# A change to a kernel

A Trainium2 kernel in Tile for eight cores. Each change is traced through the code before it is run; then its result is given, and at the end why.

## The reference

~~~python
import numpy as np
import jax
import jax.numpy as jnp
def _softmax(x, axis=-1):
    return jax.nn.softmax(x, axis=axis)
def _gelu(x):
    return jax.nn.gelu(x, approximate=True)
def _silu(x):
    return jax.nn.silu(x)
def _sigmoid(x):
    return jax.nn.sigmoid(x)
def _layernorm(x, axis=-1, eps=1e-5):
    m = jnp.mean(x, axis=axis, keepdims=True)
    v = jnp.var(x, axis=axis, keepdims=True)
    return (x - m) / jnp.sqrt(v + eps)
def _scatter_add(tgt, idx, src, axis=0):
    return tgt.at[idx].add(src)
def _segment_sum(src, seg, n):
    return jax.ops.segment_sum(src, seg, n)
kernel_name = 'mk_conv_seq_d1_conv_nchw256_3f3193'
def setup_float32(seed: int = 0):
    np.random.seed(seed)
    _w = jnp.asarray
    def _rec_inputs():
        import jax
        import jax.numpy as jnp
        _gk = jax.random.key(0)
        x = -0.0002023 + 1 * jax.random.normal(jax.random.fold_in(_gk, 1), (32, 256, 28, 28), jnp.float32)
        return x
    x = _rec_inputs()
    def _L0_conv_setup():
        import jax, jax.numpy as jnp
        import numpy as np
        KH = KW = 9
        PAD = KH // 2
        NUM_LEVELS = 2
        ANG_LEVELS = 6
        FACBASE = 2
        NBINS = NUM_LEVELS * ANG_LEVELS
        BH, BW = (4, 3)
        EPS = 1e-05
        DN = ('NCHW', 'OIHW', 'NCHW')
        def _logpolar_masks():
            masks = np.zeros((NBINS, 1, KH, KW), np.float32)
            cy, cx = (KH // 2, KW // 2)
            two_pi = 2.0 * np.pi
            for i in range(KH):
                for j in range(KW):
                    dy, dx = (i - cy, j - cx)
                    r = np.hypot(dy, dx)
                    if r < 1.0:
                        continue
                    lev = int(np.floor(np.log(r) / np.log(FACBASE)))
                    lev = min(max(lev, 0), NUM_LEVELS - 1)
                    th = np.arctan2(dy, dx) % two_pi
                    ang = min(int(th / (two_pi / ANG_LEVELS)), ANG_LEVELS - 1)
                    masks[lev * ANG_LEVELS + ang, 0, i, j] = 1.0
            cnt = masks.sum(axis=(1, 2, 3), keepdims=True)
            return masks / np.maximum(cnt, 1.0)
        _MASKS = _logpolar_masks()
        def log_pooling(x):
            B, C, H, W = x.shape
            k = jnp.asarray(_MASKS, dtype=x.dtype)
            y = jax.lax.conv_general_dilated(x.reshape(B * C, 1, H, W), k, (1, 1), [(PAD, PAD), (PAD, PAD)], dimension_numbers=DN)
            y = y.reshape(B, C, BH, BW, H, W)
            y = y.transpose(0, 1, 4, 2, 5, 3)
            return y.reshape(B, C, BH * H, BW * W)
        key = jax.random.key(0)
        ks = jax.random.split(key, 4)
        B, C, H, W = (32, 256, 28, 28)
        return {'x': jax.random.normal(ks[0], (B, C, H, W), jnp.float32), 'w_conv1': jax.random.normal(ks[1], (C, C, BH, BW), jnp.float32) * 0.02, 'w_center': jax.random.normal(ks[2], (C, C, 1, 1), jnp.float32) * 0.05, 'b_center': jax.random.normal(ks[3], (C,), jnp.float32) * 0.01, 'gamma': jnp.ones((C,), jnp.float32), 'beta': jnp.zeros((C,), jnp.float32)}
    _L0_conv_all = _L0_conv_setup()
    _L0_conv_in = {k: v for k, v in _L0_conv_all.items() if k in ('w_conv1', 'w_center', 'b_center', 'gamma', 'beta', )}
    del _L0_conv_all
    return {
        "x": x,
        "L0_conv_w_conv1": _L0_conv_in["w_conv1"],
        "L0_conv_w_center": _L0_conv_in["w_center"],
        "L0_conv_b_center": _L0_conv_in["b_center"],
        "L0_conv_gamma": _L0_conv_in["gamma"],
        "L0_conv_beta": _L0_conv_in["beta"],
    }
def reference_float32(x, L0_conv_w_conv1, L0_conv_w_center, L0_conv_b_center, L0_conv_gamma, L0_conv_beta):
    import jax
    import jax.numpy as jnp
    def _L0_conv_ref(x, w_conv1, w_center, b_center, gamma, beta):
        import jax, jax.numpy as jnp
        import numpy as np
        KH = KW = 9
        PAD = KH // 2
        NUM_LEVELS = 2
        ANG_LEVELS = 6
        FACBASE = 2
        NBINS = NUM_LEVELS * ANG_LEVELS
        BH, BW = (4, 3)
        EPS = 1e-05
        DN = ('NCHW', 'OIHW', 'NCHW')
        def _logpolar_masks():
            masks = np.zeros((NBINS, 1, KH, KW), np.float32)
            cy, cx = (KH // 2, KW // 2)
            two_pi = 2.0 * np.pi
            for i in range(KH):
                for j in range(KW):
                    dy, dx = (i - cy, j - cx)
                    r = np.hypot(dy, dx)
                    if r < 1.0:
                        continue
                    lev = int(np.floor(np.log(r) / np.log(FACBASE)))
                    lev = min(max(lev, 0), NUM_LEVELS - 1)
                    th = np.arctan2(dy, dx) % two_pi
                    ang = min(int(th / (two_pi / ANG_LEVELS)), ANG_LEVELS - 1)
                    masks[lev * ANG_LEVELS + ang, 0, i, j] = 1.0
            cnt = masks.sum(axis=(1, 2, 3), keepdims=True)
            return masks / np.maximum(cnt, 1.0)
        _MASKS = _logpolar_masks()
        def log_pooling(x):
            B, C, H, W = x.shape
            k = jnp.asarray(_MASKS, dtype=x.dtype)
            y = jax.lax.conv_general_dilated(x.reshape(B * C, 1, H, W), k, (1, 1), [(PAD, PAD), (PAD, PAD)], dimension_numbers=DN)
            y = y.reshape(B, C, BH, BW, H, W)
            y = y.transpose(0, 1, 4, 2, 5, 3)
            return y.reshape(B, C, BH * H, BW * W)
        xp = log_pooling(x)
        out = jax.lax.conv_general_dilated(xp, w_conv1, (BH, BW), 'VALID', dimension_numbers=DN)
        out = out + jax.lax.conv_general_dilated(x, w_center, (1, 1), 'VALID', dimension_numbers=DN)
        out = out + b_center[None, :, None, None]
        mean = out.mean(axis=(0, 2, 3), keepdims=True)
        var = out.var(axis=(0, 2, 3), keepdims=True)
        out = (out - mean) * jax.lax.rsqrt(var + EPS)
        out = out * gamma[None, :, None, None] + beta[None, :, None, None]
        return jax.nn.relu(out + x)
    def _gn(v, G=32, eps=1e-5):
        B_, C_, H_, W_ = v.shape
        g = v.reshape(B_, G, C_ // G, H_, W_)
        m = jnp.mean(g, axis=(2, 3, 4), keepdims=True)
        s = jnp.var(g, axis=(2, 3, 4), keepdims=True)
        return ((g - m) / jnp.sqrt(s + eps)).reshape(v.shape)
    def _ln_c(v, eps=1e-6):
        m = jnp.mean(v, axis=1, keepdims=True)
        s = jnp.var(v, axis=1, keepdims=True)
        return (v - m) / jnp.sqrt(s + eps)
    def _ln_t(v, eps=1e-5):
        m = jnp.mean(v, axis=-1, keepdims=True)
        s = jnp.var(v, axis=-1, keepdims=True)
        return (v - m) / jnp.sqrt(s + eps)
    def _to_tokens(v):
        B_, C_, H_, W_ = v.shape
        return v.reshape(B_, C_, H_ * W_).transpose(0, 2, 1)
    def _from_tokens(t, like):
        B_, C_, H_, W_ = like.shape
        return t.transpose(0, 2, 1).reshape(B_, C_, H_, W_)
    x = _L0_conv_ref(x, L0_conv_w_conv1, L0_conv_w_center, L0_conv_b_center, L0_conv_gamma, L0_conv_beta)
    return x
_drawn_inputs = setup_float32
def setup_float32(seed=0):
    import zlib
    import numpy as np
    out = dict(_drawn_inputs(seed))
    spreads = {'L0_conv_gamma': (1.0, 0.2), 'L0_conv_beta': (0.0, 0.1)}
    factors = {}
    for name, (base, spread) in spreads.items():
        noise = np.random.default_rng([zlib.crc32(name.encode()), seed]).standard_normal(out[name].shape)
        drawn = base * np.exp(spread * noise) if base else spread * noise
        out[name] = jnp.asarray(drawn.astype(out[name].dtype))
    for name, factor in factors.items():
        out[name] = (out[name] * factor).astype(out[name].dtype)
    return out
def setup_inputs():
    return {k: jnp.asarray(v).astype(jnp.bfloat16) for k, v in setup_float32(0).items()}
def reference(**inputs):
    out = reference_float32(**{k: v.astype(jnp.float32) for k, v in inputs.items()})
    return jax.tree.map(lambda v: v.astype(jnp.bfloat16), out)
~~~

## The kernel

This version passes the check below.

~~~python
import ml_dtypes
import numpy as np
from concourse import mybir, bass
from concourse.libnrt import PhysicalAddress
from concourse.replica_groups import get_dma_mask_from_physical, logical_to_physical_core_id
BF = mybir.dt.bfloat16
F32 = mybir.dt.float32
ALU = mybir.AluOpType
ACTF = mybir.ActivationFunctionType
ENG = mybir.EngineType
EPS = 1e-5
NI = 4
HW = 784
def input_shard_spec():
    return {"x": (("core_a", "core_b", "hbm"), None, None, None)}
TAPS = [(-1, 1.0), (1, 1.0), (2, 1.0), (4, 1.0), (5, 1.0), (0, 1 / 2), (3, 1 / 2),
        (7, 1 / 11), (10, 1 / 11), (8, 1 / 11), (11, 1 / 11), (6, 1 / 14), (9, 1 / 14)]
VALID = [(0, 28, 0, 28), (0, 27, 0, 28), (0, 27, 1, 28), (1, 28, 0, 28), (1, 28, 0, 27),
         (0, 28, 0, 27), (0, 28, 1, 28),
         (0, 26, 0, 28), (2, 28, 0, 28), (0, 27, 2, 28), (1, 28, 0, 26), (0, 28, 0, 26), (0, 28, 2, 28)]
SHIFT = [(0, 0), (1, 0), (1, -1), (-1, 0), (-1, 1)]
WBATCH = [(0, 1), (1, 5), (5, 7), (7, 11), (11, 13)]
ORDER = [0, 1, 2, 3, 4, 5, 6, 7, 8, 9, 10, 11, 12]
GROUPS = [(0, 128, 1), (128, 64, 2), (192, 32, 4), (224, 32, 4)]
def kernel(tc, ins, outs):
    nc = tc.nc
    x = ins["x"].rearrange("i c h w -> c i (h w)")
    w1 = ins["L0_conv_w_conv1"]
    wc = ins["L0_conv_w_center"]
    out = outs[0].rearrange("i c h w -> i c (h w)")
    ident_np = np.eye(128, dtype=np.float32)
    sel_np = np.zeros((128, 3, 128), np.float32)
    p = np.arange(128)
    for k, (m, wgt) in enumerate([(128, 1 / 8), (64, 1 / 16), (32, 1 / 32)]):
        sel_np[:, k, :] = ((p[:, None] % m) == (p[None, :] % m)) * wgt
    ident_d = nc.inline_tensor(ident_np.astype(ml_dtypes.bfloat16))
    sel_d = nc.inline_tensor(sel_np.reshape(128, 384))
    with (
        tc.sbuf_pool(name="sb", bufs=1) as pool,
        tc.sbuf_pool(name="rot", bufs=2) as rot,
        tc.psum_pool(name="ps", bufs=1) as pp,
        tc.tile_pool(name="dr", bufs=1, space=bass.MemoryType.DRAM) as dpool,
    ):
        xc = [pool.tile([128, 2, HW], BF, name=f"xc{i}") for i in range(NI)]
        v2 = [pool.tile([128, 2, 29, 28], BF, name=f"v2_{i}") for i in range(NI)]
        S = [[pool.tile([128, 2, VALID[t][1] - VALID[t][0], VALID[t][3] - VALID[t][2]], BF, name=f"s{t}_{i}")
              for i in range(NI)] for t in (7, 9, 11)]
        b32 = [pool.tile([128, 2, 33, 32], BF, name=f"b32_{i}") for i in range(NI)]
        b33 = [pool.tile([128, 2, 30, 32], BF, name=f"b33_{i}") for i in range(NI)]
        b34 = [pool.tile([128, 2, 31, 32], BF, name=f"b34_{i}") for i in range(NI)]
        h2s = [pool.tile([128, 2, 36, 32], BF, name=f"h2_{k}") for k in range(2)]
        h5s = [pool.tile([128, 2, 36, 32], BF, name=f"h5_{k}") for k in range(2)]
        h3 = pool.tile([128, 2, 36, 32], BF, name="h3")
        wraw = [[pool.tile([128, 128, 12], BF, name=f"wraw{ct}", tag=f"wraw{ct}") for ct in range(2)] for o in range(2)]
        wcr = pool.tile([128, 2, 256], BF, name="wcr")
        wt = [[pool.tile([128, 2 * (b - a), 128], BF, name=f"wt{o}_{a}") for (a, b) in WBATCH] for o in range(2)]
        ident = pool.tile([128, 128], BF, name="ident")
        sel = pool.tile([128, 3, 128], F32, name="sel")
        warm = pool.tile([128, 512], BF, name="warm")
        ones8 = pool.tile([8, 1], F32, name="ones8")
        eps_t = pool.tile([128, 1], F32, name="eps_t")
        convA = pool.tile([128, NI, HW], BF, name="convA")
        prm = pool.tile([3, 256], BF, name="prm")
        prmx = pool.tile([3, 4, 128], BF, name="prmx")
        par = pool.tile([128, 4, 3], F32, name="par")
        ys = [pool.tile([128, n, HW], BF, name=f"y{g}") for g, n in enumerate((4, 2, 1, 1))]
        res = [None] + [pool.tile([128, n, HW], BF, name=f"res{g}") for g, n in ((1, 2), (2, 1), (3, 1))]
        rs = [pool.tile([8, 256], F32, name=f"rs{g}") for g in range(4)]
        recv = [dpool.tile([8, 128, 4 // GROUPS[g][2], HW], BF, name=f"recv{g}") for g in range(4)]
        def load_x(eng, i):
            eng.dma_start(out=xc[i][:], in_=x[:, i, :].rearrange("(k p) f -> p k f", p=128))
        nc.sync.dma_start(out=ident[:], in_=nc_const(nc, ident_d))
        load_x(nc.sync, 0)
        nc.scalar.dma_start(out=wcr[:], in_=wc.rearrange("(o p) c h w -> p o (c h w)", p=128))
        w1r = w1.rearrange("o c h w -> o c (h w)")
        for ct in range(2):
            nc.sync.dma_start(out=wraw[0][ct][:], in_=w1r[0:128, ct * 128:ct * 128 + 128, :])
        for i in range(1, NI):
            load_x(nc.sync, i)
        for i in (2, 3):
            nc.sync.dma_start(out=v2[i][:, :, 0:28, :].rearrange("p k r c -> p k (r c)"),
                              in_=x[:, i, :].rearrange("(k p) f -> p k f", p=128))
        for ct in range(2):
            nc.sync.dma_start(out=wraw[1][ct][:], in_=w1r[128:256, ct * 128:ct * 128 + 128, :])
        for k, nm in enumerate(("gamma", "beta", "b_center")):
            nc.sync.dma_start(out=prm[k:k + 1, :], in_=ins["L0_conv_" + nm].rearrange("(a c) -> a c", a=1))
        nc.sync.dma_start(out=sel[:].rearrange("p a b -> p (a b)"), in_=nc_const(nc, sel_d))
        for pr in range(2):
            nc.sync.dma_start(out=res[1][:, pr, :], in_=ins["x"][2 * pr:2 * pr + 2, 128:192].rearrange("i c h w -> i c (h w)"))
        for g in (2, 3):
            c0 = GROUPS[g][0]
            nc.sync.dma_start(out=res[g][:, 0, :], in_=ins["x"][:, c0:c0 + 32].rearrange("i c h w -> i c (h w)"))
        nc.vector.memset(warm[:], 0.0)
        nc.vector.memset(ones8[:], 1.0)
        nc.vector.memset(eps_t[:], EPS)
        for k in range(2):
            nc.vector.memset(h2s[k][:], 0.0)
        nc.vector.memset(h3[:, :, 3:4, 0:30], 0.0)
        nc.vector.memset(h3[:, :, 32:34, 0:30], 0.0)
        def borders(i):
            if i < 2:
                nc.gpsimd.memset(h5s[i][:, :, 2:4, :], 0.0)
                nc.gpsimd.memset(h5s[i][:, :, 32:34, :], 0.0)
                nc.gpsimd.memset(h5s[i][:, :, 4:32, 28:32], 0.0)
            nc.gpsimd.memset(b32[i][:, :, 0:2, :], 0.0)
            nc.gpsimd.memset(b32[i][:, :, 31:33, :], 0.0)
            nc.gpsimd.memset(b32[i][:, :, 2:31, 30:32], 0.0)
            nc.gpsimd.memset(b33[i][:, :, :, 30:32], 0.0)
            nc.gpsimd.memset(b34[i][:, :, :, 30:32], 0.0)
        def prep_weights(o):
            for bi, (a, b) in enumerate(WBATCH):
                pt = pp.tile([128, 1024], BF, name="wps", tag="conv", bufs=7)
                n = 0
                for t in range(a, b):
                    for ct in range(2):
                        bn = TAPS[t][0]
                        src = wcr[:, o, ct * 128:ct * 128 + 128] if bn < 0 else wraw[o][ct][:, :, bn]
                        nc.tensor.transpose(pt[:, n * 128:n * 128 + 128], src, ident[:])
                        n += 1
                nc.scalar.activation(wt[o][bi][:].rearrange("p a b -> p (a b)"), pt[:, 0:n * 128], ACTF.Copy, scale=TAPS[a][1])
        def wblk(o, t, ct, c0, n):
            for bi, (a, b) in enumerate(WBATCH):
                if a <= t < b:
                    return wt[o][bi][:, 2 * (t - a) + ct, c0:c0 + n]
        def add(o_, a_, b_):
            nc.vector.tensor_tensor(o_, a_, b_, ALU.add)
        def rows(t):
            return t.rearrange("p k (r c) -> p k r c", c=28)
        def flat(t, a, n):
            return t.rearrange("p k r c -> p k (r c)")[:, :, a:a + n]
        def pair_rows(i):
            src = rows(xc[i][:])
            if i < 2:
                nc.gpsimd.tensor_tensor(v2[i][:, :, 1:28, :], src[:, :, 0:27, :], src[:, :, 1:28, :], ALU.add)
                nc.gpsimd.tensor_copy(v2[i][:, :, 0:29:28, :], src[:, :, 0:28:27, :])
            else:
                nc.gpsimd.dma_start(out=flat(v2[i][:], 28, 756), in_=xc[i][:, :, 0:756], accum_op=ALU.add)
                nc.gpsimd.tensor_copy(v2[i][:, :, 28, :], src[:, :, 27, :])
        def edges(i):
            nc.scalar.activation(h2s[i % 2][:, :, 4:32, 1:30:28], rows(xc[i][:])[:, :, :, 0:28:27], ACTF.Copy)
        def pool_image(i):
            X = rows(xc[i][:])
            h2, h5 = h2s[i % 2], h5s[i % 2]
            B2, B3, B4 = b32[i], b33[i], b34[i]
            add(h2[:, :, 4:32, 2:29], X[:, :, :, 0:27], X[:, :, :, 1:28])
            add(h3[:, :, 4:32, 0:28], h2[:, :, 4:32, 0:28], X)
            nc.vector.tensor_copy(h3[:, :, 4:32, 28:30], h2[:, :, 4:32, 28:30])
            add(h5[:, :, 4:32, 0:28], h2[:, :, 4:32, 0:28], h3[:, :, 4:32, 2:30])
            add(B2[:, :, 2:31, 0:30], h3[:, :, 3:32, 0:30], h3[:, :, 4:33, 0:30])
            nc.gpsimd.tensor_tensor(S[0][i][:], B2[:, :, 5:31, 1:29], h5[:, :, 8:34, 0:28], ALU.add)
            add(B3[:, :, :, 0:30], B2[:, :, 1:31, 0:30], h3[:, :, 4:34, 0:30])
            add(B4[:, :, :, 0:30], B2[:, :, 0:31, 0:30], B2[:, :, 2:33, 0:30])
            add(S[1][i][:], B3[:, :, 3:30, 0:26], h2[:, :, 8:35, 0:26])
            add(S[2][i][:], B4[:, :, 3:31, 4:30], h2[:, :, 8:36, 5:31])
            nc.gpsimd.dma_start(out=flat(B2[:], 2 * 32 + 1, 25 * 32 + 28), in_=flat(h5[:], 2 * 32, 25 * 32 + 28), accum_op=ALU.add)
            nc.gpsimd.dma_start(out=flat(B3[:], 4, 26 * 32 + 26), in_=flat(h2[:], 32 + 5, 26 * 32 + 26), accum_op=ALU.add)
            nc.gpsimd.dma_start(out=flat(B4[:], 0, 27 * 32 + 26), in_=flat(h2[:], 0, 27 * 32 + 26), accum_op=ALU.add)
        def moving(t, ct, i, r0, r1):
            a, b, c0, c1 = VALID[t]
            if t < 5:
                dy, dx = SHIFT[t]
                return xc[i][:, ct].rearrange("p (r c) -> p r c", c=28)[:, r0 + dy:r1 + dy, c0 + dx:c1 + dx]
            if t == 5:
                return v2[i][:, ct, r0 + 1:r1 + 1, c0 + 1:c1 + 1]
            if t == 6:
                return v2[i][:, ct, r0:r1, c0 - 1:c1 - 1]
            if t == 8:
                return b32[i][:, ct, r0 - a + 2:r1 - a + 2, 1:29]
            if t == 10:
                return b33[i][:, ct, r0 - a:r1 - a, 4:30]
            if t == 12:
                return b34[i][:, ct, r0 - a:r1 - a, 0:26]
            return S[(t - 7) // 2][i][:, ct, r0 - a:r1 - a, :]
        def new_tile():
            return pp.tile([128, 512], F32, name="cps", tag="conv", bufs=7)
        def conv_taps(ps, g, imgs, h, taps):
            c0, n, par_imgs = GROUPS[g]
            for t in taps:
                a, b, x0, x1 = VALID[t]
                r0, r1 = max(a, 14 * h), min(b, 14 * h + 14)
                for ct in range(2):
                    for j, i in enumerate(imgs):
                        o_ = ps[j * n:(j + 1) * n, 0:392].rearrange("p (r c) -> p r c", c=28)[:, r0 - 14 * h:r1 - 14 * h, x0:x1]
                        kw = {} if n == 128 else dict(tile_position=(0, j * n))
                        nc.tensor.matmul(o_, lhsT=wblk(c0 // 128, t, ct, c0 % 128, n), rhs=moving(t, ct, i, r0, r1),
                                         start=(t == 0 and ct == 0), stop=(t == ORDER[-1] and ct == 1), **kw)
        groups = [list(range(8))]
        with tc.manual_schedule(engines={ENG.PE, ENG.DVE, ENG.Activation, ENG.Pool}), tc.collective(replica_groups=groups, shared_outs=[r[:] for r in rs] + [r[:] for r in recv], sems=8) as cc:
            def send_stats(g, st):
                mv = pool.tile([128, 2], F32, name=f"mv{g}")
                nc.vector.bn_aggr(mv[:], st[:].rearrange("p a b -> p (a b)"))
                nc.vector.scalar_tensor_tensor(mv[:, 1:2], mv[:, 0:1], mv[:, 0:1], mv[:, 1:2], ALU.mult, ALU.add)
                pr = pp.tile([128, 512], F32, name="sps", tag="stat", bufs=1)
                k = min(g, 2)
                for q in range(2):
                    nc.tensor.matmul(pr[0:1, q * 128:q * 128 + 128], lhsT=mv[:, q:q + 1], rhs=sel[:, k, :], start=True, stop=True)
                row = pool.tile([1, 256], F32, name=f"row{g}")
                nc.scalar.activation(row[:], pr[0:1, 0:256], ACTF.Copy)
                inc = cc.remote_dma_broadcast_einops(rs[g][:], row[:], remote_sem=cc.sems[g], repeat="R p f -> S (R p) f")
                cc.wait_inc(cc.sems[g], inc, acquire=[rs[g][:]])
            def coefficients(g):
                pt = pp.tile([128, 512], F32, name="sps2", tag="stat", bufs=1)
                for q in range(2):
                    nc.tensor.matmul(pt[:, q:q + 1], lhsT=rs[g][:, q * 128:q * 128 + 128], rhs=ones8[:], start=True, stop=True)
                tot = pool.tile([128, 8], F32, name=f"tot{g}")
                nc.vector.tensor_copy(tot[:, 0:2], pt[:, 0:2])
                m, e2, nv, sd, a, nm, sh = (tot[:, q:q + 1] for q in range(7))
                nc.vector.scalar_tensor_tensor(nv, m, m, e2, ALU.mult, ALU.subtract)
                nc.vector.tensor_scalar(nv, nv, 0.0, -1.0, ALU.min, ALU.mult)
                nc.scalar.activation(sd, nv, ACTF.Sqrt, bias=eps_t[:])
                nc.vector.tensor_tensor(nm, m, par[:, g, 2:3], ALU.add)
                nc.vector.tensor_tensor(nm, par[:, g, 2:3], nm, ALU.subtract)
                nc.vector.reciprocal(sd, sd)
                nc.vector.tensor_tensor(a, sd, par[:, g, 0:1], ALU.mult)
                nc.vector.scalar_tensor_tensor(sh, nm, a, par[:, g, 1:2], ALU.mult, ALU.add)
                return a, sh
            def epilogue(g, a, sh, k, src, resid):
                z = rot.tile([128, 392], F32, name="z", bufs=3)
                nc.vector.scalar_tensor_tensor(z[:], src, a, resid, ALU.mult, ALU.add)
                dst = ys[g][:].rearrange("p i f -> p (i f)")[:, k * 392:(k + 1) * 392]
                nc.scalar.activation(dst, z[:], ACTF.Relu, bias=sh)
            def deliver(g):
                c0, n, par_imgs = GROUPS[g]
                nj = 4 // par_imgs
                for arm in tc.SwitchCoreId([ENG.Pool, ENG.SP], n=128):
                    r = arm.logical % 8
                    if r == 0:
                        cc.wait_entry_barrier(synchronizes=[])
                        if par_imgs == 1:
                            nc.sync.dma_start(out=out[0:4, c0:c0 + n, :].rearrange("i c f -> c i f"), in_=ys[g][:])
                        else:
                            for q in range(nj):
                                nc.sync.dma_start(out=out[par_imgs * q:par_imgs * (q + 1), c0:c0 + n, :], in_=ys[g][:, q, :])
                        tot = 0
                        for s in range(1, 8):
                            sp = arm.logical + s
                            m = get_dma_mask_from_physical(logical_to_physical_core_id(sp), arm.pa.phys)
                            tot += bin(m).count("1")
                        cc.wait_inc(cc.sems[4 + g], tot, acquire=[recv[g][:]])
                        for q in range(nj):
                            for i in range(par_imgs):
                                k = q * par_imgs + i
                                nc.sync.dma_start(
                                    out=out[4 + k:32:4, c0:c0 + n, :].rearrange("s c f -> c s f"),
                                    in_=recv[g][1:8, i * n:(i + 1) * n, q, :].rearrange("s c f -> c s f"))
                    else:
                        dst = PhysicalAddress.from_phys(logical_to_physical_core_id(arm.logical - r))
                        m = get_dma_mask_from_physical(arm.pa.phys, dst.phys)
                        o_ = recv[g][r]
                        cc.remote_dma(o_, ys[g][:], remote_sem=cc.sems[4 + g], pid=dst.pnc, routing_id=dst.rid, dma_engine_mask=m)
            wps = pp.tile([128, 512], F32, name="wps0", tag="stat", bufs=1)
            for _ in range(10):
                nc.tensor.matmul(wps[:], lhsT=warm[:, 0:128], rhs=warm[:], start=True, stop=True)
            act0 = pool.tile([1, 1], F32, name="act0")
            nc.scalar.activation(act0[:], eps_t[0:1, :], ACTF.Sqrt)
            borders(0)
            pair_rows(0)
            edges(0)
            prep_weights(0)
            edges(1)
            pair_rows(1)
            pool_image(0)
            pair_rows(2)
            pair_rows(3)
            borders(1)
            L0, L1 = ORDER[:7], ORDER[7:]
            A = {}
            for i, h in ((0, 0), (0, 1), (1, 0), (1, 1)):
                A[i, h] = new_tile()
                conv_taps(A[i, h], 0, [i], h, L0)
            prep_weights(1)
            for i, h in ((2, 0), (2, 1), (3, 0)):
                A[i, h] = new_tile()
                conv_taps(A[i, h], 0, [i], h, L0)
            pool_image(1)
            borders(2)
            edges(2)
            pool_image(2)
            borders(3)
            for g, (c0, n, reps) in enumerate(GROUPS):
                for j in range(reps):
                    nc.scalar.activation(prmx[:, g, j * n:(j + 1) * n], prm[:, c0:c0 + n], ACTF.Copy)
            ppar = pp.tile([128, 512], F32, name="ppar", tag="stat", bufs=1)
            for g in range(4):
                nc.tensor.matmul(ppar[:, 3 * g:3 * g + 3], lhsT=prmx[:, g, :], rhs=ident[0:3, 0:3], start=True, stop=True)
            nc.scalar.activation(par[:].rearrange("p a b -> p (a b)"), ppar[:, 0:12], ACTF.Copy)
            def finish_A(i, h):
                conv_taps(A[i, h], 0, [i], h, L1)
                nc.scalar.activation(convA[:, i, 392 * h:392 * h + 392], A[i, h][:, 0:392], ACTF.Copy)
            finish_A(0, 0)
            finish_A(0, 1)
            A[3, 1] = new_tile()
            conv_taps(A[3, 1], 0, [3], 1, L0)
            finish_A(1, 0)
            finish_A(1, 1)
            edges(3)
            pool_image(3)
            stA = pool.tile([128, 8, 6], F32, name="stA")
            for i in (2, 3):
                for h in range(2):
                    finish_A(i, h)
            for i in range(NI):
                for h in range(2):
                    nc.vector.bn_stats(stA[:, 2 * i + h, :], convA[:, i, 392 * h:392 * h + 392])
            def close(g):
                a, sh = coefficients(g)
                for k, src in enumerate(srcs[g]):
                    if g == 0:
                        i, h = k // 2, k % 2
                        resid = xc[i][:, 0, 392 * h:392 * h + 392]
                    else:
                        resid = res[g][:].rearrange("p i f -> p (i f)")[:, k * 392:(k + 1) * 392]
                    epilogue(g, a, sh, k, src, resid)
                deliver(g)
            srcs = {0: [convA[:, i, 392 * h:392 * h + 392] for i in range(NI) for h in range(2)]}
            stats = {0: stA}
            for g in range(1, 4):
                c0, n, par_imgs = GROUPS[g]
                nj = 4 // par_imgs
                srcs[g] = []
                stats[g] = pool.tile([128, 2 * nj, 6], F32, name=f"st{g}")
                for k in range(2 * nj):
                    q, h = k // 2, k % 2
                    imgs = list(range(q * par_imgs, (q + 1) * par_imgs))
                    ps = new_tile()
                    if k == 0:
                        conv_taps(ps, g, imgs, h, ORDER[:4])
                        send_stats(g - 1, stats[g - 1])
                        conv_taps(ps, g, imgs, h, ORDER[4:])
                    elif k == 1:
                        conv_taps(ps, g, imgs, h, ORDER[:8])
                        close(g - 1)
                        conv_taps(ps, g, imgs, h, ORDER[8:])
                    else:
                        conv_taps(ps, g, imgs, h, ORDER)
                    nc.vector.bn_stats(stats[g][:, k, :], ps[:, 0:392])
                    srcs[g].append(ps[:, 0:392])
            send_stats(3, stats[3])
            close(3)
def nc_const(nc, t):
    return t[:, :]
~~~

## The check

Each version is built for the chip and then run in the instruction-level simulator with its race detector on. The run must end, and the outputs must be finite and agree with the reference within bounds. A version can fail by a data race, a semaphore race, a deadlock, NaN or inf, wrong values, a read of memory that it has not written, or a refusal by the build. The simulator fills memory that was never written with NaN and refuses most reads of bytes that still belong to an earlier tile. Tile gives a tile its slot at its first write; tiles of one tag take their slots in the order in which the code first writes them, while other ready work may be reordered; a deadlock over slots is found when the kernel is built. The race detector takes semaphore waits and drains, with what follows from them, as order. Queue order serves between TensorE's matmuls and transposes, except in the row-tile case below; on another engine it does not order a compute instruction's write after an earlier compute instruction's read, whatever the distance. It also counts as data races, when nothing orders them, two engines on one PSUM bank and 32-partition quadrant, reads included; two matmuls from different row tiles of one tiling mode into one bank and quadrant; and two Pool instructions in which different Q7 cores both read or both write the same 16 partitions, the cores being counted from each operand's start partition. A wait on an engine's compute instruction covers its earlier compute instructions. Most reads of SBUF or PSUM bytes last written under another tensor's name are refused, padding included.

## Change 1, to the kernel above

~~~diff
--- before.py
+++ after.py
@@ -8,6 +8,7 @@
 ALU = mybir.AluOpType
 ACTF = mybir.ActivationFunctionType
 ENG = mybir.EngineType
+AXX = mybir.AxisListType.X
 EPS = 1e-5
 NI = 4
 HW = 784
@@ -48,25 +49,44 @@
         b32 = [pool.tile([128, 2, 33, 32], BF, name=f"b32_{i}") for i in range(NI)]
         b33 = [pool.tile([128, 2, 30, 32], BF, name=f"b33_{i}") for i in range(NI)]
         b34 = [pool.tile([128, 2, 31, 32], BF, name=f"b34_{i}") for i in range(NI)]
-        h2s = [pool.tile([128, 2, 36, 32], BF, name=f"h2_{k}") for k in range(2)]
-        h5s = [pool.tile([128, 2, 36, 32], BF, name=f"h5_{k}") for k in range(2)]
-        h3 = pool.tile([128, 2, 36, 32], BF, name="h3")
-        wraw = [[pool.tile([128, 128, 12], BF, name=f"wraw{ct}", tag=f"wraw{ct}") for ct in range(2)] for o in range(2)]
-        wcr = pool.tile([128, 2, 256], BF, name="wcr")
-        wt = [[pool.tile([128, 2 * (b - a), 128], BF, name=f"wt{o}_{a}") for (a, b) in WBATCH] for o in range(2)]
+        arena = pool.tile([128, 18944], BF, name="arena")
+        used = [0]
+        def carve(*shape):
+            n = int(np.prod(shape))
+            v = arena[:, used[0]:used[0] + n]
+            used[0] += n
+            if len(shape) == 3:
+                v = v.rearrange("p (a b c) -> p a b c", a=shape[0], b=shape[1])
+            elif len(shape) == 2:
+                v = v.rearrange("p (a b) -> p a b", a=shape[0])
+            return v
+        h2s = [carve(2, 36, 32) for k in range(2)]
+        h5s = [carve(2, 36, 32) for k in range(2)]
+        h3 = carve(2, 36, 32)
+        wr = [carve(128, 12) for ct in range(2)]
+        wraw = [wr, wr]
+        wcr = carve(2, 256)
+        wt = [[carve(2 * (b - a), 128) for (a, b) in WBATCH],
+              [pool.tile([128, 2 * (b - a), 128], BF, name=f"wt1_{a}")[:] for (a, b) in WBATCH]]
+        warm = carve(512)
+        rxA = arena[:, 0:7 * 2 * HW].rearrange("p (s i f) -> p s i f", s=7, i=2)
+        rxD = arena[:, 7 * 2 * HW:7 * 2 * HW + 8 * HW].rearrange("p (s f) -> p s f", s=8)
+        resD = pool.tile([128, 8, HW], BF, name="resD")
+        mvD = pool.tile([128, 8, 2], F32, name="mvD")
         ident = pool.tile([128, 128], BF, name="ident")
         sel = pool.tile([128, 3, 128], F32, name="sel")
-        warm = pool.tile([128, 512], BF, name="warm")
         ones8 = pool.tile([8, 1], F32, name="ones8")
-        eps_t = pool.tile([128, 1], F32, name="eps_t")
+        zero_t = pool.tile([128, 1], F32, name="zero_t")
         convA = pool.tile([128, NI, HW], BF, name="convA")
         prm = pool.tile([3, 256], BF, name="prm")
         prmx = pool.tile([3, 4, 128], BF, name="prmx")
         par = pool.tile([128, 4, 3], F32, name="par")
-        ys = [pool.tile([128, n, HW], BF, name=f"y{g}") for g, n in enumerate((4, 2, 1, 1))]
-        res = [None] + [pool.tile([128, n, HW], BF, name=f"res{g}") for g, n in ((1, 2), (2, 1), (3, 1))]
-        rs = [pool.tile([8, 256], F32, name=f"rs{g}") for g in range(4)]
-        recv = [dpool.tile([8, 128, 4 // GROUPS[g][2], HW], BF, name=f"recv{g}") for g in range(4)]
+        ys = [convA, pool.tile([128, 2, HW], BF, name="y1"), pool.tile([128, 1, HW], BF, name="y2")]
+        res = [None, pool.tile([128, 2, HW], BF, name="res1"), pool.tile([128, 1, HW], BF, name="res2"), resD]
+        rs = [pool.tile([8, 256], F32, name=f"rs{g}") for g in range(3)]
+        recvA = dpool.tile([8, 128, 2, HW], BF, name="recvA")
+        recv = [None] + [dpool.tile([8, 128, 4 // GROUPS[g][2], HW], BF, name=f"recv{g}") for g in (1, 2)]
+        fence = dpool.tile([1, 2], F32, name="fence")
         def load_x(eng, i):
             eng.dma_start(out=xc[i][:], in_=x[:, i, :].rearrange("(k p) f -> p k f", p=128))
         nc.sync.dma_start(out=ident[:], in_=nc_const(nc, ident_d))
@@ -74,27 +94,28 @@
         nc.scalar.dma_start(out=wcr[:], in_=wc.rearrange("(o p) c h w -> p o (c h w)", p=128))
         w1r = w1.rearrange("o c h w -> o c (h w)")
         for ct in range(2):
-            nc.sync.dma_start(out=wraw[0][ct][:], in_=w1r[0:128, ct * 128:ct * 128 + 128, :])
+            nc.sync.dma_start(out=wraw[0][ct], in_=w1r[0:128, ct * 128:ct * 128 + 128, :])
         for i in range(1, NI):
             load_x(nc.sync, i)
         for i in (2, 3):
             nc.sync.dma_start(out=v2[i][:, :, 0:28, :].rearrange("p k r c -> p k (r c)"),
                               in_=x[:, i, :].rearrange("(k p) f -> p k f", p=128))
-        for ct in range(2):
-            nc.sync.dma_start(out=wraw[1][ct][:], in_=w1r[128:256, ct * 128:ct * 128 + 128, :])
-        for k, nm in enumerate(("gamma", "beta", "b_center")):
-            nc.sync.dma_start(out=prm[k:k + 1, :], in_=ins["L0_conv_" + nm].rearrange("(a c) -> a c", a=1))
-        nc.sync.dma_start(out=sel[:].rearrange("p a b -> p (a b)"), in_=nc_const(nc, sel_d))
-        for pr in range(2):
-            nc.sync.dma_start(out=res[1][:, pr, :], in_=ins["x"][2 * pr:2 * pr + 2, 128:192].rearrange("i c h w -> i c (h w)"))
-        for g in (2, 3):
-            c0 = GROUPS[g][0]
-            nc.sync.dma_start(out=res[g][:, 0, :], in_=ins["x"][:, c0:c0 + 32].rearrange("i c h w -> i c (h w)"))
-        nc.vector.memset(warm[:], 0.0)
+        def late_loads():
+            for ct in range(2):
+                nc.sync.dma_start(out=wraw[1][ct], in_=w1r[128:256, ct * 128:ct * 128 + 128, :])
+            for k, nm in enumerate(("gamma", "beta", "b_center")):
+                nc.sync.dma_start(out=prm[k:k + 1, :], in_=ins["L0_conv_" + nm].rearrange("(a c) -> a c", a=1))
+            nc.sync.dma_start(out=sel[:].rearrange("p a b -> p (a b)"), in_=nc_const(nc, sel_d))
+            for pr in range(2):
+                nc.sync.dma_start(out=res[1][:, pr, :], in_=ins["x"][2 * pr:2 * pr + 2, 128:192].rearrange("i c h w -> i c (h w)"))
+            for g in (2, 3):
+                c0 = GROUPS[g][0]
+                nc.sync.dma_start(out=res[g][:, 0, :], in_=ins["x"][:, c0:c0 + 32].rearrange("i c h w -> i c (h w)"))
+        nc.vector.memset(warm, 0.0)
         nc.vector.memset(ones8[:], 1.0)
-        nc.vector.memset(eps_t[:], EPS)
+        nc.vector.memset(zero_t[:], 0.0)
         for k in range(2):
-            nc.vector.memset(h2s[k][:], 0.0)
+            nc.vector.memset(h2s[k], 0.0)
         nc.vector.memset(h3[:, :, 3:4, 0:30], 0.0)
         nc.vector.memset(h3[:, :, 32:34, 0:30], 0.0)
         def borders(i):
@@ -117,7 +138,7 @@
                         src = wcr[:, o, ct * 128:ct * 128 + 128] if bn < 0 else wraw[o][ct][:, :, bn]
                         nc.tensor.transpose(pt[:, n * 128:n * 128 + 128], src, ident[:])
                         n += 1
-                nc.scalar.activation(wt[o][bi][:].rearrange("p a b -> p (a b)"), pt[:, 0:n * 128], ACTF.Copy, scale=TAPS[a][1])
+                nc.scalar.activation(wt[o][bi].rearrange("p a b -> p (a b)"), pt[:, 0:n * 128], ACTF.Copy, scale=TAPS[a][1])
         def wblk(o, t, ct, c0, n):
             for bi, (a, b) in enumerate(WBATCH):
                 if a <= t < b:
@@ -152,9 +173,9 @@
             add(B4[:, :, :, 0:30], B2[:, :, 0:31, 0:30], B2[:, :, 2:33, 0:30])
             add(S[1][i][:], B3[:, :, 3:30, 0:26], h2[:, :, 8:35, 0:26])
             add(S[2][i][:], B4[:, :, 3:31, 4:30], h2[:, :, 8:36, 5:31])
-            nc.gpsimd.dma_start(out=flat(B2[:], 2 * 32 + 1, 25 * 32 + 28), in_=flat(h5[:], 2 * 32, 25 * 32 + 28), accum_op=ALU.add)
-            nc.gpsimd.dma_start(out=flat(B3[:], 4, 26 * 32 + 26), in_=flat(h2[:], 32 + 5, 26 * 32 + 26), accum_op=ALU.add)
-            nc.gpsimd.dma_start(out=flat(B4[:], 0, 27 * 32 + 26), in_=flat(h2[:], 0, 27 * 32 + 26), accum_op=ALU.add)
+            nc.gpsimd.dma_start(out=flat(B2[:], 2 * 32 + 1, 25 * 32 + 28), in_=flat(h5, 2 * 32, 25 * 32 + 28), accum_op=ALU.add)
+            nc.gpsimd.dma_start(out=flat(B3[:], 4, 26 * 32 + 26), in_=flat(h2, 32 + 5, 26 * 32 + 26), accum_op=ALU.add)
+            nc.gpsimd.dma_start(out=flat(B4[:], 0, 27 * 32 + 26), in_=flat(h2, 0, 27 * 32 + 26), accum_op=ALU.add)
         def moving(t, ct, i, r0, r1):
             a, b, c0, c1 = VALID[t]
             if t < 5:
@@ -185,40 +206,81 @@
                         nc.tensor.matmul(o_, lhsT=wblk(c0 // 128, t, ct, c0 % 128, n), rhs=moving(t, ct, i, r0, r1),
                                          start=(t == 0 and ct == 0), stop=(t == ORDER[-1] and ct == 1), **kw)
         groups = [list(range(8))]
-        with tc.manual_schedule(engines={ENG.PE, ENG.DVE, ENG.Activation, ENG.Pool}), tc.collective(replica_groups=groups, shared_outs=[r[:] for r in rs] + [r[:] for r in recv], sems=8) as cc:
+        with tc.manual_schedule(engines={ENG.PE, ENG.DVE, ENG.Activation, ENG.Pool, ENG.SP}), tc.collective(
+                replica_groups=groups, sems=10,
+                shared_outs=[r[:] for r in rs] + [rxA, rxD, resD[:], mvD[:], recvA[:], recv[1][:], recv[2][:]]) as cc:
+            sem_stats, sem_A, sem_data = cc.sems[0:3], cc.sems[3:5], {1: cc.sems[5], 2: cc.sems[6]}
+            sem_res, sem_mvD, sem_rawD = cc.sems[7:10]
+            def to_rank0(arm, dst, src, sem):
+                r = arm.logical % 8
+                home = PhysicalAddress.from_phys(logical_to_physical_core_id(arm.logical - r))
+                m = get_dma_mask_from_physical(arm.pa.phys, home.phys)
+                cc.remote_dma(dst, src, remote_sem=sem, pid=home.pnc, routing_id=home.rid, dma_engine_mask=m)
+            def arrivals(arm, sem, times, acquire):
+                tot = 0
+                for r in range(1, 8):
+                    m = get_dma_mask_from_physical(logical_to_physical_core_id(arm.logical + r), arm.pa.phys)
+                    tot += bin(m).count("1")
+                cc.wait_inc(sem, times * tot, acquire=acquire)
+            def moments(mv, st):
+                nc.vector.bn_aggr(mv, st[:].rearrange("p a b -> p (a b)"))
+                nc.vector.scalar_tensor_tensor(mv[:, 1:2], mv[:, 0:1], mv[:, 0:1], mv[:, 1:2], ALU.mult, ALU.add)
             def send_stats(g, st):
                 mv = pool.tile([128, 2], F32, name=f"mv{g}")
-                nc.vector.bn_aggr(mv[:], st[:].rearrange("p a b -> p (a b)"))
-                nc.vector.scalar_tensor_tensor(mv[:, 1:2], mv[:, 0:1], mv[:, 0:1], mv[:, 1:2], ALU.mult, ALU.add)
+                moments(mv[:], st)
                 pr = pp.tile([128, 512], F32, name="sps", tag="stat", bufs=1)
                 k = min(g, 2)
                 for q in range(2):
                     nc.tensor.matmul(pr[0:1, q * 128:q * 128 + 128], lhsT=mv[:, q:q + 1], rhs=sel[:, k, :], start=True, stop=True)
                 row = pool.tile([1, 256], F32, name=f"row{g}")
                 nc.scalar.activation(row[:], pr[0:1, 0:256], ACTF.Copy)
-                inc = cc.remote_dma_broadcast_einops(rs[g][:], row[:], remote_sem=cc.sems[g], repeat="R p f -> S (R p) f")
-                cc.wait_inc(cc.sems[g], inc, acquire=[rs[g][:]])
-            def coefficients(g):
+                inc = cc.remote_dma_broadcast_einops(rs[g][:], row[:], remote_sem=sem_stats[g], repeat="R p f -> S (R p) f")
+                cc.wait_inc(sem_stats[g], inc, acquire=[rs[g][:]])
+                return row
+            def coefficients(g, pt):
+                tot = pool.tile([128, 8], F32, name=f"tot{g}")
+                nc.vector.tensor_copy(tot[:, 0:2], pt[:, 0:2])
+                m, e2, var, a, nm, sh = (tot[:, q:q + 1] for q in range(6))
+                gamma, beta, bias = (par[:, g, q:q + 1] for q in range(3))
+                nc.vector.scalar_tensor_tensor(var, m, m, e2, ALU.mult, ALU.subtract, reverse1=True)
+                nc.vector.scalar_tensor_tensor(nm, m, bias, bias, ALU.add, ALU.subtract, reverse1=True)
+                nc.vector.tensor_scalar(var, var, 0.0, EPS, ALU.max, ALU.add)
+                nc.scalar.activation(var, var, ACTF.Sqrt)
+                nc.vector.reciprocal(var, var)
+                nc.vector.tensor_tensor(a, var, gamma, ALU.mult)
+                nc.vector.scalar_tensor_tensor(sh, nm, a, beta, ALU.mult, ALU.add)
+                return a, sh
+            def totals(g):
                 pt = pp.tile([128, 512], F32, name="sps2", tag="stat", bufs=1)
                 for q in range(2):
                     nc.tensor.matmul(pt[:, q:q + 1], lhsT=rs[g][:, q * 128:q * 128 + 128], rhs=ones8[:], start=True, stop=True)
-                tot = pool.tile([128, 8], F32, name=f"tot{g}")
-                nc.vector.tensor_copy(tot[:, 0:2], pt[:, 0:2])
-                m, e2, nv, sd, a, nm, sh = (tot[:, q:q + 1] for q in range(7))
-                nc.vector.scalar_tensor_tensor(nv, m, m, e2, ALU.mult, ALU.subtract)
-                nc.vector.tensor_scalar(nv, nv, 0.0, -1.0, ALU.min, ALU.mult)
-                nc.scalar.activation(sd, nv, ACTF.Sqrt, bias=eps_t[:])
-                nc.vector.tensor_tensor(nm, m, par[:, g, 2:3], ALU.add)
-                nc.vector.tensor_tensor(nm, par[:, g, 2:3], nm, ALU.subtract)
-                nc.vector.reciprocal(sd, sd)
-                nc.vector.tensor_tensor(a, sd, par[:, g, 0:1], ALU.mult)
-                nc.vector.scalar_tensor_tensor(sh, nm, a, par[:, g, 1:2], ALU.mult, ALU.add)
-                return a, sh
+                return pt
             def epilogue(g, a, sh, k, src, resid):
                 z = rot.tile([128, 392], F32, name="z", bufs=3)
                 nc.vector.scalar_tensor_tensor(z[:], src, a, resid, ALU.mult, ALU.add)
                 dst = ys[g][:].rearrange("p i f -> p (i f)")[:, k * 392:(k + 1) * 392]
                 nc.scalar.activation(dst, z[:], ACTF.Relu, bias=sh)
+            def deliver_A(h):
+                for arm in tc.SwitchCoreId([ENG.Pool, ENG.SP], n=128):
+                    r = arm.logical % 8
+                    if r == 0:
+                        cc.wait_entry_barrier(synchronizes=[])
+                        nc.sync.dma_start(out=out[2 * h:2 * h + 2, 0:128, :].rearrange("i c f -> c i f"),
+                                          in_=convA[:, 2 * h:2 * h + 2, :])
+                        arrivals(arm, sem_A[h], 1, [recvA[:]] if h else [rxA])
+                        if h == 0:
+                            out_A(0)
+                    else:
+                        to_rank0(arm, recvA[r] if h else rxA[:, r - 1], convA[:, 2 * h:2 * h + 2, :], sem_A[h])
+            def out_A(h):
+                for s in range(1, 8):
+                    nc.sync.dma_start(out=out[4 * s + 2 * h:4 * s + 2 * h + 2, 0:128, :].rearrange("i c f -> c i f"),
+                                      in_=recvA[s] if h else rxA[:, s - 1])
+            def out_A_rest(row):
+                for arm in tc.SwitchCoreId([ENG.SP], n=128):
+                    if arm.logical % 8 == 0:
+                        nc.sync.dma_start(out=fence[:], in_=row[:, 0:2])
+                        out_A(1)
             def deliver(g):
                 c0, n, par_imgs = GROUPS[g]
                 nj = 4 // par_imgs
@@ -226,17 +288,9 @@
                     r = arm.logical % 8
                     if r == 0:
                         cc.wait_entry_barrier(synchronizes=[])
-                        if par_imgs == 1:
-                            nc.sync.dma_start(out=out[0:4, c0:c0 + n, :].rearrange("i c f -> c i f"), in_=ys[g][:])
-                        else:
-                            for q in range(nj):
-                                nc.sync.dma_start(out=out[par_imgs * q:par_imgs * (q + 1), c0:c0 + n, :], in_=ys[g][:, q, :])
-                        tot = 0
-                        for s in range(1, 8):
-                            sp = arm.logical + s
-                            m = get_dma_mask_from_physical(logical_to_physical_core_id(sp), arm.pa.phys)
-                            tot += bin(m).count("1")
-                        cc.wait_inc(cc.sems[4 + g], tot, acquire=[recv[g][:]])
+                        for q in range(nj):
+                            nc.sync.dma_start(out=out[par_imgs * q:par_imgs * (q + 1), c0:c0 + n, :], in_=ys[g][:, q, :])
+                        arrivals(arm, sem_data[g], 1, [recv[g][:]])
                         for q in range(nj):
                             for i in range(par_imgs):
                                 k = q * par_imgs + i
@@ -244,19 +298,42 @@
                                     out=out[4 + k:32:4, c0:c0 + n, :].rearrange("s c f -> c s f"),
                                     in_=recv[g][1:8, i * n:(i + 1) * n, q, :].rearrange("s c f -> c s f"))
                     else:
-                        dst = PhysicalAddress.from_phys(logical_to_physical_core_id(arm.logical - r))
-                        m = get_dma_mask_from_physical(arm.pa.phys, dst.phys)
-                        o_ = recv[g][r]
-                        cc.remote_dma(o_, ys[g][:], remote_sem=cc.sems[4 + g], pid=dst.pnc, routing_id=dst.rid, dma_engine_mask=m)
+                        to_rank0(arm, recv[g][r], ys[g][:], sem_data[g])
+            def send_to_rank0(*sends):
+                for arm in tc.SwitchCoreId([ENG.Pool], n=128):
+                    r = arm.logical % 8
+                    if r:
+                        for dst, src, sem in sends:
+                            to_rank0(arm, dst(r), src, sem)
+            def finish_D(srcs):
+                c0, n, par_imgs = GROUPS[3]
+                tot = pool.tile([128, 2], F32, name="totD")
+                pt = pp.tile([128, 512], F32, name="sps3", tag="stat", bufs=1)
+                z = [xc[k][:].rearrange("p k f -> p (k f)").bitcast(F32) for k in range(4)]
+                for arm in tc.SwitchCoreId([ENG.Pool, ENG.SP, ENG.DVE, ENG.Activation, ENG.PE], n=128):
+                    if arm.logical % 8:
+                        continue
+                    cc.wait_entry_barrier(synchronizes=[])
+                    arrivals(arm, sem_res, 1, [resD[:, 1:8, :]])
+                    arrivals(arm, sem_mvD, 1, [mvD[:, 1:8, :]])
+                    arrivals(arm, sem_rawD, 2, [rxD[:, 1:8, :]])
+                    nc.vector.tensor_reduce(tot[:], mvD[:].rearrange("p r q -> p q r"), AXX, ALU.add)
+                    nc.tensor.matmul(pt[:, 0:2], lhsT=sel[:, 2, :], rhs=tot[:], start=True, stop=True)
+                    a, sh = coefficients(3, pt)
+                    for s in range(8):
+                        nc.vector.scalar_tensor_tensor(z[s % 4], rxD[:, s, :], a, resD[:, s, :], ALU.mult, ALU.add)
+                        nc.scalar.activation(rxD[:, s, :], z[s % 4], ACTF.Relu, bias=sh)
+                        nc.sync.dma_start(out=out[4 * s:4 * s + 4, c0:c0 + n, :], in_=rxD[:, s, :])
             wps = pp.tile([128, 512], F32, name="wps0", tag="stat", bufs=1)
             for _ in range(10):
-                nc.tensor.matmul(wps[:], lhsT=warm[:, 0:128], rhs=warm[:], start=True, stop=True)
+                nc.tensor.matmul(wps[:], lhsT=warm[:, 0:128], rhs=warm, start=True, stop=True)
             act0 = pool.tile([1, 1], F32, name="act0")
-            nc.scalar.activation(act0[:], eps_t[0:1, :], ACTF.Sqrt)
+            nc.scalar.activation(act0[:], zero_t[0:1, :], ACTF.Sqrt)
             borders(0)
             pair_rows(0)
             edges(0)
             prep_weights(0)
+            late_loads()
             edges(1)
             pair_rows(1)
             pool_image(0)
@@ -277,6 +354,8 @@
             edges(2)
             pool_image(2)
             borders(3)
+            edges(3)
+            pool_image(3)
             for g, (c0, n, reps) in enumerate(GROUPS):
                 for j in range(reps):
                     nc.scalar.activation(prmx[:, g, j * n:(j + 1) * n], prm[:, c0:c0 + n], ACTF.Copy)
@@ -293,8 +372,7 @@
             conv_taps(A[3, 1], 0, [3], 1, L0)
             finish_A(1, 0)
             finish_A(1, 1)
-            edges(3)
-            pool_image(3)
+            send_to_rank0((lambda r: resD[:, r, :], resD[:, 0, :], sem_res))
             stA = pool.tile([128, 8, 6], F32, name="stA")
             for i in (2, 3):
                 for h in range(2):
@@ -303,7 +381,7 @@
                 for h in range(2):
                     nc.vector.bn_stats(stA[:, 2 * i + h, :], convA[:, i, 392 * h:392 * h + 392])
             def close(g):
-                a, sh = coefficients(g)
+                a, sh = coefficients(g, totals(g))
                 for k, src in enumerate(srcs[g]):
                     if g == 0:
                         i, h = k // 2, k % 2
@@ -311,7 +389,10 @@
                     else:
                         resid = res[g][:].rearrange("p i f -> p (i f)")[:, k * 392:(k + 1) * 392]
                     epilogue(g, a, sh, k, src, resid)
-                deliver(g)
+                    if g == 0 and k % 4 == 3:
+                        deliver_A(k // 4)
+                if g:
+                    deliver(g)
             srcs = {0: [convA[:, i, 392 * h:392 * h + 392] for i in range(NI) for h in range(2)]}
             stats = {0: stA}
             for g in range(1, 4):
@@ -325,7 +406,9 @@
                     ps = new_tile()
                     if k == 0:
                         conv_taps(ps, g, imgs, h, ORDER[:4])
-                        send_stats(g - 1, stats[g - 1])
+                        row = send_stats(g - 1, stats[g - 1])
+                        if g == 2:
+                            out_A_rest(row)
                         conv_taps(ps, g, imgs, h, ORDER[4:])
                     elif k == 1:
                         conv_taps(ps, g, imgs, h, ORDER[:8])
@@ -335,7 +418,13 @@
                         conv_taps(ps, g, imgs, h, ORDER)
                     nc.vector.bn_stats(stats[g][:, k, :], ps[:, 0:392])
                     srcs[g].append(ps[:, 0:392])
-            send_stats(3, stats[3])
-            close(3)
+                    if g == 3:
+                        if k == 1:
+                            moments(mvD[:, 0, :], stats[3])
+                            send_to_rank0((lambda r: mvD[:, r, :], mvD[:, 0, :], sem_mvD))
+                        piece = slice(392 * k, 392 * k + 392)
+                        nc.scalar.activation(rxD[:, 0, piece], ps[:, 0:392], ACTF.Copy)
+                        send_to_rank0((lambda r: rxD[:, r, piece], rxD[:, 0, piece], sem_rawD))
+            finish_D(srcs[3])
 def nc_const(nc, t):
     return t[:, :]
~~~

### Trace

1. The hunks, in order.
 - Constants: `AXX` is added.
 - Tiles: `h2s`, `h5s`, `h3`, both `wraw` pairs, `wcr`, `wt[0]` and `warm` become views of `arena` [128, 18944]. `rxA` and `rxD` lie over them. `resD`, `mvD`, `recvA`, `fence` and `zero_t` are new; `ys[0]` is `convA`; `ys[3]`, `rs[3]`, `recv[0]` and `recv[3]` go.
 - Loads: the second weight half, parameters, `sel` and residuals move into `late_loads()` after `prep_weights(0)`, with SP now in the manual schedule.
 - Semaphores: 8 become 10, split among stats, A, data, res, mvD and rawD.
 - `coefficients` is rewritten with `reverse1=True`; `deliver_A`, `out_A_rest`, `send_to_rank0` and `finish_D` are new.
 - `edges(3)` and `pool_image(3)` move earlier. Group 3 sends moments and raw convolution to rank 0.

2. Does the arena hold its views? `h2s` takes 0..4608, `h5s` ..9216, `h3` ..11520, `wr` ..14592, `wcr` ..15104, `wt[0]` (26 blocks of 128) ..18432, `warm` ..18944. The total is exact. `rxA` is 7·2·784 = 10976 elements, 0..10976. `rxD` is 8·784 = 6272, 10976..17248. The two do not overlap each other; `rxA` covers h2, h5 and most of h3, `rxD` covers the h3 tail, `wr`, `wcr` and part of `wt[0]`.

3. Space per partition, in bytes: xc 12544, v2 12992, S 34528, b32 16896, b33 15360, b34 15872, arena 37888, wt1 6656, resD 12544, convA 6272, y1/y2/res1/res2 9408, z 4704, rs and rows 6144, ident and sel 1792, other small tiles about 2.5 KB. The sum is near 196000 against about 212992 usable. It fits with well over 5 KiB left.

4. Can a peer write rank 0's `rxA` while rank 0 still uses h2, h3 or h5? A peer sends `convA` after its `epilogue`, whose `a, sh` come from `totals(0)`, which reads `rs[0]` after `cc.wait_inc(sem_stats[0], ...)`. That total includes rank 0's row. Rank 0's row follows `bn_aggr` of `stA`, hence every `finish_A`. The tap reads wait for S (Pool and DVE reads of h5, h2) and for the three accumulating DMAs reading h5 and h2 into b32, b33, b34. Image 3 is included, since `pool_image(3)` precedes. DVE reads of h3 precede `bn_aggr` on that engine, whose completion covers earlier ones. Every old access is therefore before the send.

5. The same question for `rxD`. `wt[0]` is read only where `c0 // 128 == 0`, which is group 0; groups 1 to 3 have c0 = 128, 192, 224 and use `wt[1]`, a separate tile. The `wraw` transposes of `prep_weights(1)` come earlier on PE than rank 0's stat matmul for group 0. Raw sends happen in group 3, on peers that have passed stats 0. Rank 0's own `rxD[:, 0, piece]` copy (10976..11760) is a local access on the tile that Tile tracks. This closes too.

6. `wraw[1]` is now the same bytes as `wraw[0]`. The reload sits after `prep_weights(0)` in code order, so its DMA waits for the transposes' reads; `prep_weights(1)` waits for it. SP issues nothing before it that depends on `prep_weights(1)`. `prm`, `sel`, `res[1]`, `res[2]`, `resD[:, 0]` are queued behind and all are read later in code. No cycle.

7. `edges(3)` and `pool_image(3)` earlier: Activation writes `h2s[1]` after image 1's readers, which are DVE work and Pool DMAs issued in `pool_image(1)`. None of those waits for a later Activation instruction. `borders(3)` precedes the use of b32[3]. No deadlock here.

8. `deliver_A`. h=0 after k=3: images 0 and 1, halves complete. Rank 0 waits `sem_A[0]` for seven transfers, then writes `out[4s:4s+2]`. h=1 after k=7: `recvA[s]`, s=1..7, goes to `out[4s+2:4s+4]` in `out_A_rest`. The wait and acquire are in `deliver_A(1)`, earlier in code than the read. `epilogue` in place: `z` is read from `convA`, then Relu writes the same slice; later slices are disjoint from those in flight.

9. Can rank 0's wait hang? Peers need rank 0's stats 0, already broadcast, to send A; they need nothing later. `out_A_rest` adds only `fence[:] <- row[:, 0:2]`, both [1, 2] fp32, with `row` written by Activation. Data waits for groups 1 and 2 keep their form.

10. Semaphore counts. Each sender uses one mask from sender to home, and `arrivals` adds the same masks over r=1..7. `sem_res` and `sem_mvD` receive one send per peer, `sem_rawD` two (k=0, 1), waited at `2 * tot`. Only the full total is waited, so partial mixes of the two pieces do not meet it. `sem_A` has one semaphore per half. The unpacking of ten agrees.

11. Is the group 3 PSUM tile touched by two engines at once? `nc.vector.bn_stats(..., ps[:, 0:392])` and `nc.scalar.activation(rxD[:, 0, piece], ps[:, 0:392], ACTF.Copy)` read one bank. The Trainium skill's PSUM page says that ScalarE-read against VectorE-read on one bank and quadrant is a collision. Tile serializes any same-bank pair of two engines within a tensor, reads too, so the pair is ordered.

12. Arithmetic. `e2 - m*m` through `reverse1`, clamped at 0, plus EPS, Sqrt, reciprocal: the former result. `nm = bias - (m + bias)`, as before. D: `tot` sums mvD over 8 ranks as [128, 2]; `sel[:, 2, :]` is 1/32 over four partition groups, 4·8 = 32 terms. Rows p = image·32 + channel match the DMA into `out[4s:4s+4, 224:256]`. The raw values are bf16 as group 0's already were. `resD[:, s]` holds rank s's residual.

13. `finish_D` operands: `z` is xc viewed as fp32, 1568 bf16 = 784 fp32; xc's last readers are local and tracked. z index s%4 reuse waits for Activation. `rxD[:, 1:8]`, `resD[:, 1:8]`, `mvD[:, 1:8]` are acquired first; slot 0 of each is local. No unwritten read.

14. Remaining doubts: `coefficients` allocates `tot3` inside an arm while the loop may trace several rank-0 arms; the first `cc.remote_dma` is now in an arm rank 0 skips, without `wait_entry_barrier` there; `shared_outs` holds views. How the builder treats these is not printed, and no printed line makes any of them fail.

15. No fault found. The riskiest new access is a peer's write into `rxA` over live pooling buffers, closed by `cc.wait_inc(sem_stats[g], inc, acquire=[rs[g][:]])` ahead of every send into `rxA`. The bank shared by `bn_stats` and the copy ranks second. The forecast is a pass, with the unseen builder rules as the remaining risk.

Verdict before the run: it passes the check (chance of passing: 71 in 100).

### Result

The version passed the check.

## Why change 1 passed

A near version gave wrong values:

~~~text
AssertionError: relative error 4.385321e-01 > 2e-2
assert 0.43853207938962957 < 0.02
~~~

From that version to this one:

~~~diff
--- before.py
+++ after.py
@@ -101,14 +101,15 @@
             nc.sync.dma_start(out=v2[i][:, :, 0:28, :].rearrange("p k r c -> p k (r c)"),
                               in_=x[:, i, :].rearrange("(k p) f -> p k f", p=128))
-        for ct in range(2):
-            nc.sync.dma_start(out=wraw[1][ct], in_=w1r[128:256, ct * 128:ct * 128 + 128, :])
-        for k, nm in enumerate(("gamma", "beta", "b_center")):
-            nc.sync.dma_start(out=prm[k:k + 1, :], in_=ins["L0_conv_" + nm].rearrange("(a c) -> a c", a=1))
-        nc.sync.dma_start(out=sel[:].rearrange("p a b -> p (a b)"), in_=nc_const(nc, sel_d))
-        for pr in range(2):
-            nc.sync.dma_start(out=res[1][:, pr, :], in_=ins["x"][2 * pr:2 * pr + 2, 128:192].rearrange("i c h w -> i c (h w)"))
-        for g in (2, 3):
-            c0 = GROUPS[g][0]
-            nc.sync.dma_start(out=res[g][:, 0, :], in_=ins["x"][:, c0:c0 + 32].rearrange("i c h w -> i c (h w)"))
+        def late_loads():
+            for ct in range(2):
+                nc.sync.dma_start(out=wraw[1][ct], in_=w1r[128:256, ct * 128:ct * 128 + 128, :])
+            for k, nm in enumerate(("gamma", "beta", "b_center")):
+                nc.sync.dma_start(out=prm[k:k + 1, :], in_=ins["L0_conv_" + nm].rearrange("(a c) -> a c", a=1))
+            nc.sync.dma_start(out=sel[:].rearrange("p a b -> p (a b)"), in_=nc_const(nc, sel_d))
+            for pr in range(2):
+                nc.sync.dma_start(out=res[1][:, pr, :], in_=ins["x"][2 * pr:2 * pr + 2, 128:192].rearrange("i c h w -> i c (h w)"))
+            for g in (2, 3):
+                c0 = GROUPS[g][0]
+                nc.sync.dma_start(out=res[g][:, 0, :], in_=ins["x"][:, c0:c0 + 32].rearrange("i c h w -> i c (h w)"))
         nc.vector.memset(warm, 0.0)
         nc.vector.memset(ones8[:], 1.0)
@@ -333,4 +334,5 @@
             edges(0)
             prep_weights(0)
+            late_loads()
             edges(1)
             pair_rows(1)
~~~

The near version broke at the weight staging. `wr = [carve(128, 12) for ct in range(2)]` with `wraw = [wr, wr]` makes both output halves one view of one tile. The old kernel had a separate tile for each half, under one tag with `bufs=1`: the two shared a slot, and the second tile's load, though written before `prep_weights(0)`, got that slot only after the first tile's last read. The rule comes from Tile's dependency tracking: it follows the accesses in code order, so a read gets the latest write traced before it. It orders a traced order but does not know that an earlier value was still wanted.

In this version, `late_loads()` stands after `prep_weights(0)`, so the load of `w1r[128:256, ...]` is a write after the transposes' reads and waits for them. `prep_weights(1)` then reads the second half.

The near version issues the same load before `prep_weights(0)`. The transposes for o=0 then read output channels 128 to 255. `wt[0]` gets the wrong weights in 12 of its 13 taps; the centre tap comes from `wcr` and stays right. Group 0, channels 0 to 127, is therefore convolved with the other half's filters. That is finite and ordered, so the message reports only the value: `0.43853207938962957 < 0.02` fails. The two versions differ by nothing but the position of these loads, which pins the cause. The other loads moved along have tiles of their own and were not at risk.

On a chip. No chip run of this version is shown, and a pass in the simulator leaves that open.

The trace in hindsight. The forecast was right. Step 6 decided it: "The reload sits after `prep_weights(0)` in code order, so its DMA waits for the transposes' reads". It is the right line for the right reason, though step 15 ranked `rxA` and the shared PSUM bank as riskier and did not name the reload.

Step 9 is false in "`out_A_rest` adds only `fence[:] <- row[:, 0:2]`": it also calls `out_A(1)`, seven output DMAs reading `recvA[1]` to `recvA[7]`, as step 8 had said.

The recounted arena offsets, the space sum near 196000 bytes and the semaphore totals hold. The pass settles step 14's open doubts for this build and the simulator: `tot3` inside an arm, views in `shared_outs`, and an early send without a `wait_entry_barrier` in its arm. Those rested on builder behaviour not printed.

To carry over. When two tiles that took turns in one slot become one tile, the wait for the slot is gone and Tile orders accesses by code order alone: check that each reload stands in the code after the last read of the earlier contents. Tile keeps the traced order and raises no error if that order loads too soon.
